# A change to a kernel

A Trainium2 kernel in raw Bass. Each change is traced through the code before it is run; then its result is given, and at the end why.

## The inputs

From the reference program:

~~~python
kernel_name = 'mk_gnn_resnorm_d2_gnn_r8_43d098'
~~~

The reference program's inputs, by name, type and shape:

~~~text
x: float32 [6250, 128]
src: int32 [100000]
dst: int32 [100000]
edge_attr_64: float32 [100000, 64]
edge_weight: float32 [100000]
L0_gnn_Wm: float32 [257, 128]
L0_gnn_bm: float32 [128]
L0_gnn_W1: float32 [256, 128]
L0_gnn_b1: float32 [128]
L0_gnn_W2: float32 [128, 128]
L0_gnn_b2: float32 [128]
L1_gnn_node_att_W: float32 [3, 128, 128]
L1_gnn_rel_att_W: float32 [3, 128, 128]
L1_gnn_rel_att_W1: float32 [3, 64, 128]
L1_gnn_rel_att_b1: float32 [3, 128]
L1_gnn_rel_att_W2: float32 [3, 128]
L1_gnn_rel_att_b2: float32 [3]
L1_gnn_node_fc_W: float32 [128, 128]
L1_gnn_node_fc_b: float32 [128]
L1_gnn_edge_fc_W: float32 [64, 64]
L1_gnn_edge_fc_b: float32 [64]
L1_gnn_out_fc_W: float32 [256, 128]
L1_gnn_out_fc_b: float32 [128]
L1_gnn_gate_W: float32 [128, 1]
L1_gnn_gate_b: float32 [1]
~~~

## The kernel

This version passes the check below. Parts that the changes do not touch are left out, as marked.

~~~python
from contextlib import ExitStack
import concourse.bass as bass
from concourse import mybir
F32 = mybir.dt.float32
I32 = mybir.dt.int32
BF16 = mybir.dt.bfloat16
F32R = mybir.dt.float32r
ALU = mybir.AluOpType
ACT = mybir.ActivationFunctionType
X = mybir.AxisListType.X
P = 128
N, E, D, DE, M = 6250, 100000, 128, 64, 3
# ... lines 13 to 16 left out
JP = JC * P
# ... lines 18 to 20 left out
NBLK = -(-N // P)
CB = 7
CN = CB * P
NCH = NBLK // CB
NP = NBLK * P
# ... lines 26 to 34 left out
class Count:
    def __init__(self, eng, sem, base=0):
        self.eng, self.sem, self.base, self.n = eng, sem, base, 0
    def add(self, ins):
        self.n += 1
        ins.then_inc(self.sem, 1)
        return self.n
    def wait(self, n=None):
        self.eng.wait_ge(self.sem, self.base + (self.n if n is None else n))
# ... lines 44 to 53 left out
def sems(nc, ctx, *names):
    return [ctx.enter_context(nc.semaphore(n)) for n in names]
def tensors(nc, ctx):
    def sb(name, shape, dt=F32):
        return ctx.enter_context(nc.sbuf_tensor(name, shape, dt))
    t = {}
    t["ident"] = sb("ident", [P, P])
# ... lines 61 to 69 left out
    t["has_n"] = sb("has_n", [P, NBLK])
    t["gate_n"] = sb("gate_n", [P, NBLK])
# ... lines 72 to 87 left out
def phase_tables(nc, t, i, d):
    with ExitStack() as ctx:
        (ld, ldw, cst, ch, stt, peS, peR, jr, peT, cpT, flat, back, pb, bcp, brow) = sems(
# ... lines 91 to 93 left out
        ldx = sems(nc, ctx, "a_x_even_loaded", "a_x_odd_loaded")
        bst = sems(nc, ctx, "a_b_even_stored", "a_b_odd_stored")
        ca = region(nc, ctx, "a_region", 12600)
# ... lines 97 to 130 left out
        bank = t["psum"]
        ident, ones = t["ident"], t["ones"]
        block = ctx.enter_context(nc.Block())
        NTR = 5
        @block.gpsimd
        def _(pool):
# ... lines 137 to 152 left out
            pool.wait_ge(ch, CH_TJ)
            for k in range(JC):
                pool.indirect_dma_start(job[:, k, :], None, d["tiles"],
                                        bass.IndirectOffsetOnAxis(t["tile_of_job"][:, k:k + 1], 0)).then_inc(jr, 16)
        @block.sync
        def _(sp):
# ... lines 159 to 166 left out
            for c in range(2):
                sp.dma_start(xr[c], i["xT"][:, c * CN:(c + 1) * CN]).then_inc(ldx[c % 2], 16)
            sp.dma_start(ww, i["Wm"][2 * D:2 * D + 1, :]).then_inc(ldw, 16)
            sp.wait_ge(ch, CH_REC)
# ... lines 171 to 175 left out
            for c in range(NCH):
                sp.wait_ge(bcp, c + 1)
                sp.dma_start(d["B"][c * CN:(c + 1) * CN, :].rearrange("(b p) f -> p b f", p=P),
                             v3(bo[c % 2], CB)).then_inc(bst[c % 2], 16)
                if c + 2 < NCH:
                    sp.wait_ge(pb, c + 1)
                    sp.dma_start(xr[c % 2], i["xT"][:, (c + 2) * CN:(c + 3) * CN]).then_inc(ldx[c % 2], 16)
            sp.wait_ge(ch, CH_FLAGS)
# ... lines 184 to 191 left out
            sp.wait_ge(ch, CH_BASE)
# ... lines 193 to 196 left out
            sp.wait_ge(bst[0], 16 * (NCH - NCH // 2))
            sp.wait_ge(bst[1], 16 * (NCH // 2))
# ... lines 199 to 265 left out
        def _(pe):
# ... lines 267 to 277 left out
            pe.wait_ge(ch, CH_KM)
# ... lines 279 to 281 left out
            pe.wait_ge(ch, CH_KM + 2)
# ... lines 283 to 289 left out
            pe.wait_ge(ch, CH_FLAGS)
            nc.tensor.matmul(bank[0][0:JC, 0:P], base, ident[:, :], start=True, stop=True).then_inc(peT, 1)
# ... lines 292 to 300 left out
        def _(act):
            for c in range(NCH):
                act.wait_ge(pb, c + 1)
                if c >= 2:
                    act.wait_ge(bst[c % 2], 16 * (c // 2))
                nc.scalar.activation(bo[c % 2][:, 0:4 * P], bank[4][:, :], ACT.Copy)
                nc.scalar.activation(bo[c % 2][:, 4 * P:CN], bank[5][:, 0:CN - 4 * P], ACT.Copy).then_inc(bcp, 1)
# ... lines 308 to 313 left out
    _, v = nc.values_load_multi_w_load_instructions(
        t["base_row"][0:1, bass.ds(it * IJ + q * GJ, GJ)], engines=[eng_type], min_val=0, max_val=N,
        skip_runtime_bounds_check_because="the table's entries are held to at most N when it is made")
# ... lines 317 to 319 left out
def gather_rows(nc, pool, t, table, idx, rows, idx_ready, slot_free, gathered, stored=None, ahead=False):
    nit = iterations(pool, t)
    def group(it, q):
        pool.wait_ge(idx_ready, it * NG + (q + 1))
        for sem, per in slot_free:
            pool.wait_ge(sem, it * (NG * per) + (q + 1) * per)
# ... lines 326 to 328 left out
        for j in range(GJ):
            s = q * GJ + j
            pool.indirect_dma_start(rows[:, s, :], None, table,
                                    bass.IndirectOffsetOnAxis(idx[:, s:s + 1], 0)).then_inc(gathered[q], 16)
# ... lines 333 to 337 left out
def phase_layer0(nc, t, i, d):
    with ExitStack() as ctx:
        (wld, pre, pre2, zero, idxr, p1, scd, t2, ehd, st, ex, acd, es, tm, ra, rd, dt, gc, hp, ch) = sems(
# ... lines 341 to 344 left out
        gat = sems(nc, ctx, *[f"b_gathered{q}" for q in range(NG)])
        rl = sems(nc, ctx, *[f"b_resets_loaded{q}" for q in range(NG)])
        wl = sems(nc, ctx, *[f"b_weights_row_loaded{q}" for q in range(NG)])
        el = sems(nc, ctx, *[f"b_edge_features_loaded{q}" for q in range(NG)])
        gst = sems(nc, ctx, *[f"b_gates_stored{q}" for q in range(2)])
        wfr = ctx.enter_context(nc.sbuf_tensor("b_wf", [P, 2 * M * P], F32R))
        ear = [ctx.enter_context(nc.sbuf_tensor(f"b_ea{q}", [P, GJ * P], F32R)) for q in range(2)]
        ca = region(nc, ctx, "b_region", 10800)
# ... lines 353 to 371 left out
        bank = t["psum"]
        p1b, p2b, p3b, tb, gb = bank[0:2], bank[2], bank[3], bank[4:7], bank[7]
        ident, ones = t["ident"], t["ones"]
        P3 = [p3b[:, h * 256:h * 256 + 256].rearrange("p (a j w) -> p a j w", a=2, j=GJ) for h in range(2)]
        block = ctx.enter_context(nc.Block())
        CREDIT = NG
        @block.gpsimd
        def _(pool):
            for n, (s, per) in enumerate([(scd, 1), (p1, 1), (t2, 1), (ex, 1), (st, 1), (acd, GJ), (rd, 1), (dt, 1),
                                          (ra, 2), (tm, M), (gc, 1), (es, 1), (gst[0], 4), (gst[1], 4)]):
                nc.gpsimd.memset(start[:, n:n + 1], 0.0).then_inc(s, per * CREDIT)
            gather_rows(nc, pool, t, d["B"], idx, rows, idxr, [(p1, 1)], gat, ahead=True)
        @block.sync
        def _(sp):
            sp.dma_start(weT[:, 0:DE], i["weT"]).then_inc(wld, 16)
            sp.dma_start(weT[:, DE:2 * DE], i["weT"]).then_inc(wld, 16)
            sp.dma_start(w1.rearrange("d (m f) -> d m f", m=M), i["w1"].rearrange("m d f -> d m f")).then_inc(wld, 16)
            sp.dma_start(be, i["be"]).then_inc(wld, 16)
            sp.dma_start(b1, i["b1T"]).then_inc(wld, 16)
            sp.dma_start(w2, i["w2T"]).then_inc(wld, 16)
            sp.wait_ge(zero, 2)
            sp.dma_start(ww9[0:9, :], d["ww9"]).then_inc(wld, 16)
            nit = iterations(sp, t)
            def load(it, q):
# ... lines 396 to 398 left out
                hold(sp)
                sp.dma_start(rst[s], d["reset"][bass.ds(at, G4)].partition_broadcast(P)).then_inc(rl[s], 16)
                sp.wait_ge(p1, it * NG + (q + 1))
                hold(sp)
                sp.dma_start(w9[s][0:9, :], d["w9"][:, bass.ds(at, G4)]).then_inc(wl[s], 16)
                sp.wait_ge(es, it * NG + (q + 1))
                hold(sp)
                for half in range(2):
                    sp.dma_start(ea[s][half * DE:(half + 1) * DE, :],
                                 i["eaT"][bass.ds(it * NG + q, 1), :, :].rearrange("a d e -> (a d) e")
# ... lines 409 to 411 left out
            with sp.Fori(0, nit) as it:
                for q in range(NG):
                    load(it, q + 2)
                    sp.wait_ge(gc, it * NG + (q + 1 + CREDIT))
                    hold(sp)
                    store_gates(sp, d, gout[q % 2], it * NG + q, gst[q % 2])
            sp.wait_ge(wld, 7 * 16)
            sp.wait_ge(rl[1], nit * 16 + 16)
            sp.wait_ge(wl[1], nit * 16 + 16)
            hold(sp)
            sp.wait_ge(el[1], nit * 32 + 32)
            hold(sp)
            for n in range(2):
                sp.wait_ge(gst[n], nit * 32 + 16)
            hold(sp)
        @block.tensor
        def _(pe):
            pe.wait_ge(wld, 7 * 16)
# ... lines 430 to 435 left out
            def rows_in(it, q):
# ... lines 437 to 442 left out
                for j in range(GJ):
                    last = nc.tensor.matmul(b[:, j * P:(j + 1) * P], rows[:, s * GJ + j, :], ident[:, :],
# ... lines 445 to 456 left out
            def rows_back(it, q):
                pe.wait_ge(scd, it * NG + (q + 1 + CREDIT))
                pe.wait_ge(st, it * NG + (q + CREDIT))
                for j in range(GJ):
                    last = nc.tensor.transpose(p2b[:, j * P:(j + 1) * P], scan[q % 2][:, j * P:(j + 1) * P],
                                               ident[:, :])
# ... lines 463 to 483 left out
            with pe.Fori(0, nit) as it:
# ... lines 485 to 491 left out
        def _(act):
# ... lines 493 to 500 left out
            def copy_back(it, q):
                act.wait_ge(t2, it * NG + (q + 1 + CREDIT))
                act.wait_ge(ex, it * NG + (q - 2 + 1 + CREDIT))
                nc.scalar.activation(back[q % 2], p2b[:, :], ACT.Copy).then_inc(st, 1)
            relus(0, 0)
            copy_back(0, 0)
            with act.Fori(0, nit) as it:
                for q in range(NG):
# ... lines 509 to 511 left out
                    for j in range(GJ):
                        act.wait_ge(acd, it * (NG * GJ) + ((q + CREDIT) * GJ + j))
                        nc.scalar.activation(t["acc"][:, 0:2, bass.ds(base[j], W)], P3[q % 2][:, :, j, :],
                                             ACT.Copy).then_inc(acd, 1)
                    copy_back(it, q + 1)
        @block.vector
        def _(dve):
            c = Count(dve, ch)
# ... lines 520 to 538 left out
            def ahead(it, q):
# ... lines 540 to 556 left out
                rel = t["end_col"][:, bass.ds(col, GJ)].unsqueeze(2).to_broadcast([P, GJ, W])
# ... lines 558 to 562 left out
                hold(dve)
                nc.vector.tensor_copy(idx[:, s * GJ:(s + 1) * GJ],
                                      t["src_col"][:, bass.ds(col + IJ, GJ)]).then_inc(idxr, 1)
# ... lines 566 to 570 left out
            with dve.Fori(0, nit) as it:
# ... lines 572 to 576 left out
def hold(eng):
    eng.nop(nofuse=True)
def store_gates(sp, d, src, g, sem):
    sp.dma_start(d["gates"][bass.ds(g * GJ, GJ), :].rearrange("t (m e) -> m t e", m=M),
                 src[0:M * W:W, :].rearrange("m (t e) -> m t e", t=GJ)).then_inc(sem, 16)
def phase_softmax(nc, t, i, d, gates):
    heads = M if gates else 1
    with ExitStack() as ctx:
        (ld, gat, sg, tr, fs, cl, req, giv, xr, xd, ws, wl, tr2, tr2c, ch) = sems(
            nc, ctx, *[("c_" if gates else "e_") + n for n in (
                "loaded", "gathered", "sigmoid", "transposed", "flat_stored",
                "chunks_loaded", "carry_asked", "carry_given", "exp_asked", "exp_done", "weights_stored",
                "weights_loaded", "back_transposed", "back_copied", "chain")])
        ca = region(nc, ctx, "c_region" if gates else "e_region", 11400)
# ... lines 591 to 594 left out
        minrow = [ca(P, parts=1) for _ in range(3)]
        row = ca(P, parts=1)
        crow = ca(P + 1, parts=1)
# ... lines 598 to 607 left out
        bank = t["psum"]
        ident, ones = t["ident"], t["ones"]
# ... lines 610 to 612 left out
        block = ctx.enter_context(nc.Block())
        @block.gpsimd
        def _(pool):
            if gates:
                for k in range(JC):
                    pool.indirect_dma_start(jg[:, k, :, :].rearrange("p m e -> p (m e)"), None,
                                            d["gates"][0:TC * P, :],
                                            bass.IndirectOffsetOnAxis(t["tile_of_job"][:, k:k + 1], 0)
                                            ).then_inc(gat, 16)
        @block.sync
        def _(sp):
            sp.dma_start(valid, chunk(d["valid"])).then_inc(ld, 16)
            sp.dma_start(keep, chunk(d["keep"])).then_inc(ld, 16)
            sp.dma_start(stop, chunk(d["stop"])).then_inc(ld, 16)
            if gates:
                sp.dma_start(b2, i["b2"].partition_broadcast(P)).then_inc(ld, 16)
            for m in range(heads):
                sp.wait_ge(sg, m + 1)
                sp.dma_start(jrow(d["flat"][m, :]), rows[m]).then_inc(fs, 16)
            sp.wait_ge(fs, 16 * heads)
            for m in range(heads):
                sp.wait_ge(ws, m * 17)
                sp.dma_start(v, chunk(d["flat"][m, :])).then_inc(cl, 16)
                sp.wait_ge(ws, m * 17 + 1)
                sp.dma_start(chunk(d["wflat"][m, :]), e).then_inc(ws, 16)
            sp.wait_ge(ws, 17 * heads)
            for m in range(heads):
                sp.dma_start(out[m].rearrange("p (c e) -> p c e", e=P), jrow(d["wflat"][m, :])).then_inc(wl, 16)
        @block.scalar
        def _(act):
            if gates:
                act.wait_ge(gat, 16 * JC)
                act.wait_ge(ld, 64)
                for m in range(M):
                    nc.scalar.activation(rows[m], rows[m], ACT.Sigmoid, bias=b2[:, m:m + 1]).then_inc(sg, 1)
            for m in range(heads):
                act.wait_ge(xr, m + 1)
                nc.scalar.activation(e, e, ACT.Exp).then_inc(xd, 1)
        @block.tensor
        def _(pe):
            if not gates:
                for k in range(JC):
                    last = nc.tensor.transpose(bank[2 + k // 4][:, k % 4 * P:k % 4 * P + P],
                                               t["att_col"][:, k * P:(k + 1) * P], ident[:, :])
                last.then_inc(tr, 1)
            n = 0
            for k in range(3):
                n += 1
                pe.wait_ge(req, n)
                nc.tensor.matmul(bank[0][0:1, 0:P], mins[:, k:k + 1], ident[:, :], start=True, stop=True
                                 ).then_inc(giv, 1)
            for m in range(heads):
                for last_state, off in (fwd, bwd, fwd, bwd):
                    n += 1
                    pe.wait_ge(req, n)
                    nc.tensor.matmul(bank[0][0:1, 0:P], last_state, ident[:, :], start=True, stop=True
# ... lines 669 to 674 left out
            for m in range(heads):
                for half in range(2):
                    if m:
                        pe.wait_ge(tr2c, 2 * m - 1 + half)
                    for k in range(4):
                        last = nc.tensor.transpose(bank[2 + half][:, k * P:(k + 1) * P],
                                                   out[m][:, (half * 4 + k) * P:(half * 4 + k + 1) * P], ident[:, :])
                    last.then_inc(tr2, 1)
        @block.vector
        def _(dve):
            c = Count(dve, ch)
            asked = [0]
            def ask(ins):
# ... lines 688 to 699 left out
            for k, src in enumerate((reset, keep, go)):
                ask(nc.vector.tensor_reduce(mins[:, k:k + 1], src, X, ALU.min))
                c.link(nc.vector.tensor_copy(minrow[k], bank[0][0:1, 0:P]))
            def carried(last, through, op0, op1, init, back):
                c.wait()
                ask(nc.vector.memset(crow, init))
                c.link(nc.vector.tensor_copy(row, bank[0][0:1, 0:P]))
                if back:
                    ask(nc.vector.tensor_tensor_scan(crow[:, 0:P][:, ::-1], through[:, ::-1], row[:, ::-1], init,
                                                     op0, op1))
                else:
                    ask(nc.vector.tensor_tensor_scan(crow[:, 1:P + 1], through, row, init, op0, op1))
                c.link(nc.vector.tensor_copy(ccol, bank[1][:, 0:1]))
            def over(out_, keep_, x, minrow_, op0, op1, init):
                c.link(nc.vector.tensor_tensor_scan(out_, keep_, x, init, op0, op1))
                carried(out_, minrow_, op0, op1, init, False)
                c.link(nc.vector.tensor_tensor_scan(out_, keep_, x, ccol, op0, op1))
            def handed_back():
                c.link(nc.vector.tensor_tensor(f, f, stop, ALU.mult))
                c.link(nc.vector.tensor_tensor_scan(b[:, ::-1], go[:, ::-1], f[:, ::-1], 0.0, ALU.mult, ALU.add))
                carried(b, minrow[2], ALU.mult, ALU.add, 0.0, True)
                c.link(nc.vector.tensor_tensor_scan(b[:, ::-1], go[:, ::-1], f[:, ::-1], ccol, ALU.mult, ALU.add))
            for m in range(heads):
                dve.wait_ge(cl, 16 * (m + 1))
                c.link(nc.vector.tensor_tensor(v, v, valid, ALU.mult))
                c.link(nc.vector.tensor_tensor(v, v, never, ALU.add))
                over(f, reset, v, minrow[0], ALU.add, ALU.max, -BIG)
                handed_back()
                dve.wait_ge(ws, m * 17)
                nc.vector.tensor_tensor(e, v, b, ALU.subtract).then_inc(xr, 1)
                dve.wait_ge(xd, m + 1)
                c.link(nc.vector.tensor_tensor(e, e, valid, ALU.mult))
                over(f, keep, e, minrow[1], ALU.mult, ALU.add, 0.0)
                handed_back()
                c.link(nc.vector.tensor_scalar(b, b, 0.5, None, ALU.max))
                c.link(nc.vector.reciprocal(b, b))
                nc.vector.tensor_tensor(e, e, b, ALU.mult).then_inc(ws, 1)
            for m in range(heads):
                for half in range(2):
# ... lines 739 to 745 stand in the diff
    c.wait()
    c.link(v.tensor_scalar(mean, mean, 1.0 / D, None, ALU.mult))
    for (a, z), view in parts:
        c.add(v.tensor_tensor(cen[:, a:z, :], view, mean[:, a:z].unsqueeze(2).to_broadcast([P, z - a, D]),
                              ALU.subtract))
    c.wait()
    c.link(v.tensor_tensor(sq, cen, cen, ALU.mult))
# ... lines 753 to 758 stand in the diff
    return bank[:, 0:(z - a) * P].rearrange("p (b f) -> p b f", f=P)
def phase_nodes0(nc, t, i, d):
    with ExitStack() as ctx:
        (wld, xl, sA, sF, sH, sR, sO, ask, root, ln, sT, sTc, sh, shc, x1s, hst, eps_s, free, ch) = sems(
# ... lines 763 to 776 stand in the diff
        start = ca(4)
        bank = t["psum"]
# ... lines 779 to 789 stand in the diff
                             (fc, i["fc"]), (bm, i["bm"]), (b1, i["b1"]), (fcb, i["fcb"]), (gw, i["gw"]),
# ... lines 791 to 799 stand in the diff
                sp.wait_ge(shc, c * 4 + 6)
                hold(sp)
# ... lines 802 to 813 stand in the diff
                pe.wait_ge(sF, c + 1)
                for h in range(2):
                    nc.tensor.matmul(bank[2 + h][:, 0:H], w1a, xT[:, h * H:(h + 1) * H], start=True, stop=False)
# ... lines 817 to 830 stand in the diff
                last.then_inc(sT, 1)
# ... lines 832 to 876 stand in the diff
                    at = it * CN + h * H
                    c.add(nc.vector.scalar_tensor_tensor(agg[:, h * H:(h + 1) * H], bank[h][:, 0:H], bm,
                                                         acc[:, 1, bass.ds(at, H)], ALU.add, ALU.mult))
                c.wait()
                c.add(nc.vector.tensor_tensor(agg[:, 0:H], agg[:, 0:H], acc[:, 0, bass.ds(it * CN, H)], ALU.add))
                c.add(nc.vector.tensor_tensor(agg[:, H:CN], agg[:, H:CN], acc[:, 0, bass.ds(it * CN + H, H)], ALU.add))
                c.wait()
# ... lines 884 to 898 stand in the diff
def phase_scores(nc, t, i, d):
    with ExitStack() as ctx:
        (zero, idxr, tp, hc, wbr, wbs, gw, amd, acd, ohs, ats) = sems(nc, ctx, *["d_" + n for n in (
            "zeroed", "idx_ready", "transposed", "columns_copied", "weights_built", "sums_done",
            "products_done", "products_masked", "windows_added", "one_hot", "scores_stored")])
        gat = sems(nc, ctx, *[f"d_gathered{q}" for q in range(NG)])
        sst = sems(nc, ctx, *[f"d_rows_stored{q}" for q in range(NG)])
        ca = region(nc, ctx, "d_region", 9000)
        G4 = GJ * P
        rows = ca(IJ * P).rearrange("p (s f) -> p s f", f=P)
        idx = ca(IJ, I32)
        hs = [ca(G4) for _ in range(2)]
        oh = [ca(GJ * W).rearrange("p (j w) -> p j w", j=GJ) for _ in range(2)]
        wb = [ca(GJ * M * W).rearrange("p (j m w) -> p j m w", j=GJ, m=M) for _ in range(2)]
        am = [ca(GJ * W).rearrange("p (j w) -> p j w", j=GJ) for _ in range(2)]
        start = ca(16)
        bank = t["psum"]
        tb, sb, pb = bank[0:2], bank[2:4], bank[4:6]
        acc = t["acc"]
        block = ctx.enter_context(nc.Block())
        CREDIT = NG
        @block.gpsimd
        def _(pool):
            for n, (s, per) in enumerate([(tp, 1), (hc, 1), (wbr, 1), (wbs, 1), (gw, 1), (amd, 1), (acd, GJ), (ats, 1)] + [(s, 4) for s in sst]):
                nc.gpsimd.memset(start[:, n:n + 1], 0.0).then_inc(s, per * CREDIT)
            gather_rows(nc, pool, t, d["h"], idx, rows, idxr, [(tp, 1), (wbs, 1)], gat, sst)
        @block.sync
        def _(sp):
            nit = iterations(sp, t)
            with sp.Fori(0, nit) as it:
                for q in range(NG):
                    sp.wait_ge(gat[q], it * 64 + 64)
                    hold(sp)
                    sp.dma_start(d["hsp"][bass.ds(it * NG + q, 1), :, :].rearrange("a p n -> (a p) n"),
                                 rows[:, q * GJ:(q + 1) * GJ, :].rearrange("p s f -> p (s f)")).then_inc(sst[q], 16)
            for q in range(NG):
                sp.wait_ge(sst[q], nit * 16 + 16)
            hold(sp)
        @block.tensor
        def _(pe):
            nit = iterations(pe, t)
            with pe.Fori(0, nit) as it:
                for q in range(NG):
# ... lines 942 to 945 left out
                    for j in range(GJ):
                        last = nc.tensor.transpose(tb[q % 2][:, j * P:(j + 1) * P], rows[:, q * GJ + j, :],
                                                   t["ident"][:, :])
# ... lines 949 to 958 left out
                    for j in range(GJ):
                        last = nc.tensor.matmul(pb[q % 2][:, j * W:(j + 1) * W], hs[q % 2][:, j * P:(j + 1) * P],
                                                t["hT"][:, bass.ds(base[j], W)], start=True, stop=True)
                    last.then_inc(gw, 1)
        @block.scalar
        def _(act):
            nit = iterations(act, t)
            with act.Fori(0, nit) as it:
                for q in range(NG):
                    act.wait_ge(tp, it * NG + (q + 1 + CREDIT))
                    act.wait_ge(gw, it * NG + (q - 2 + 1 + CREDIT))
                    nc.scalar.activation(hs[q % 2], tb[q % 2][:, :], ACT.Copy).then_inc(hc, 1)
        @block.vector
        def _(dve):
# ... lines 973 to 976 left out
            def weights(it, q):
# ... lines 978 to 983 left out
                nc.vector.tensor_tensor(
                    wb[q % 2], oh[q % 2].unsqueeze(2).to_broadcast([P, GJ, M, W]),
                    t["gate_col"][:, :, bass.ds(col, GJ)].rearrange("p m j -> p j m").unsqueeze(3)
# ... lines 987 to 989 left out
            with dve.Fori(0, nit) as it:
                for q in range(NG):
# ... lines 992 to 996 left out
                    hold(dve)
                    nc.vector.tensor_copy(idx[:, q * GJ:(q + 1) * GJ],
                                          t["src_col"][:, bass.ds(col + IJ, GJ)]).then_inc(idxr, 1)
                    dve.wait_ge(wbs, g + (q + 1 + CREDIT))
                    for j in range(GJ):
                        dve.wait_ge(acd, it * (NG * GJ) + ((q + CREDIT) * GJ + j))
                        w = acc[:, 1:1 + M, bass.ds(base[j], W)]
                        nc.vector.tensor_tensor(w, w, sb[q % 2][:, j * M * W:(j + 1) * M * W].rearrange(
                            "p (m w) -> p m w", m=M), ALU.add).then_inc(acd, 1)
                    dve.wait_ge(gw, g + (q + 1 + CREDIT))
# ... lines 1007 to 1010 left out
                    nc.vector.reduce_sum(t["att_col"][:, bass.ds(col, GJ)], am[q % 2], X).then_inc(ats, 1)
def phase_sums(nc, t, i, d):
    with ExitStack() as ctx:
        (ohs, war, ws, wc, wt, acd, zero) = sems(
            nc, ctx, "f_one_hot", "f_weights_built", "f_sums_done", "f_sums_copied", "f_sums_transposed",
            "f_windows_added", "f_zeroed")
        ld = sems(nc, ctx, *[f"f_rows_loaded{q}" for q in range(NG)])
        ca = region(nc, ctx, "f_region", 6000)
# ... lines 1019 to 1024 left out
        bank = t["psum"]
        into = [t["acc"][:, 0, :], t["hT"][:, :]]
        block = ctx.enter_context(nc.Block())
        CREDIT = NG
        @block.sync
        def _(sp):
            nit = iterations(sp, t)
            with sp.Fori(0, nit) as it:
                for q in range(NG):
                    sp.wait_ge(ws, it * NG + (q + 1))
                    hold(sp)
                    sp.dma_start(rows[q], d["hsp"][bass.ds(it * NG + q, 1), :, :].rearrange("a p n -> (a p) n")
                                 ).then_inc(ld[q], 16)
            sp.wait_ge(ws, nit * NG + 1)
            hold(sp)
            sp.dma_start(rows[0], d["hsp"][0, :, :]).then_inc(ld[0], 16)
        @block.tensor
        def _(pe):
            nit = iterations(pe, t)
            def sum_rows(it, q):
                pe.wait_ge(ld[q % NG], it * 16 + 16 * (q // NG + 1))
                pe.wait_ge(war, it * NG + (q + 1 + CREDIT))
                pe.wait_ge(wc, it * NG + (q - 2 + 1 + CREDIT))
                for j in range(GJ):
                    last = nc.tensor.matmul(bank[q % 2][j * W:(j + 1) * W, 0:P], wa[q % NG][:, j, :],
                                            rows[q % NG][:, j * P:(j + 1) * P], start=True, stop=True)
                last.then_inc(ws, 1)
            sum_rows(0, 0)
            with pe.Fori(0, nit) as it:
                for q in range(NG):
                    g = it * NG
                    sum_rows(it, q + 1)
                    pe.wait_ge(wc, g + (q + 1 + CREDIT))
                    pe.wait_ge(acd, it * (NG * GJ) + (q - 2 + 1 + CREDIT) * GJ)
                    nc.tensor.transpose(bank[2 + q % 2][:, 0:P], sums[q % 2], t["ident"][:, :]).then_inc(wt, 1)
        @block.scalar
        def _(act):
            nit = iterations(act, t)
            with act.Fori(0, nit) as it:
                for q in range(NG):
                    act.wait_ge(ws, it * NG + (q + 1 + CREDIT))
                    act.wait_ge(wt, it * NG + (q - 2 + 1 + CREDIT))
                    nc.scalar.activation(sums[q % 2], bank[q % 2][:, 0:P], ACT.Copy).then_inc(wc, 1)
        @block.gpsimd
        def _(pool):
            for n, (s, per) in enumerate([(ohs, 1), (war, 1), (ws, 1), (wc, 1), (wt, 1), (acd, GJ)]):
                nc.gpsimd.memset(start[:, n:n + 1], 0.0).then_inc(s, per * CREDIT)
            nit = iterations(pool, t)
            def weights(it, q):
                pool.wait_ge(ohs, it * NG + (q + 1 + CREDIT))
                pool.wait_ge(ws, it * NG + (q - NG + 1 + CREDIT))
                nc.gpsimd.tensor_tensor(
                    wa[q % NG], oh[q % NG],
                    t["att_col"][:, bass.ds(it * IJ + q * GJ, GJ)].unsqueeze(2).to_broadcast([P, GJ, W]),
                    ALU.mult).then_inc(war, 1)
            weights(0, 0)
            with pool.Fori(0, nit) as it:
                for q in range(NG):
                    weights(it, q + 1)
        @block.vector
        def _(dve):
            nc.vector.memset(t["hT"][:, :], 0.0).then_inc(zero, 1)
            dve.wait_ge(zero, 1)
            for q in range(2):
                one_hot(nc, t, t["rel_col"], q * GJ, oh[q]).then_inc(ohs, 1)
            nit = iterations(dve, t)
            with dve.Fori(0, nit) as it:
                for q in range(NG):
                    base = group_bases(nc, t, mybir.EngineType.DVE, it, q)
                    dve.wait_ge(war, it * NG + (q - 2 + 1 + CREDIT))
                    one_hot(nc, t, t["rel_col"], it * IJ + (q + 2) * GJ, oh[(q + 2) % NG]).then_inc(ohs, 1)
                    dve.wait_ge(wt, it * NG + (q + 1 + CREDIT))
                    for j in range(GJ):
                        dve.wait_ge(acd, it * (NG * GJ) + ((q + CREDIT) * GJ + j - 1))
                        w = into[j % 2][:, bass.ds(base[j], W)]
                        nc.vector.tensor_tensor(w, w, bank[2 + q % 2][:, j * W:(j + 1) * W], ALU.add).then_inc(acd, 1)
def phase_nodes1(nc, t, i, d, out):
    with ExitStack() as ctx:
        (wld, wp, wc, gs, cf, hl, xl, su, sr, sT, su_v, mx, mxc, ask, root, ln, ost, eps_s, ch) = sems(
            nc, ctx, *["g_" + n for n in (
                "weights_loaded", "weight_products", "weights_copied", "gate", "coefficients", "h_loaded", "x1_loaded",
                "out_product", "relu", "transposed", "transposed_read", "rest_mixed", "rest_chain", "root_asked",
                "root_done", "normed", "stored", "eps", "chain")])
        ca = region(nc, ctx, "g_region", 12600)
# ... lines 1109 to 1111 left out
        ob, gb, eps = ca(1), ca(1), ca(1)
        gate, cu, chh, cx = (ca(NBLK) for _ in range(4))
        u = ca(CN)
        c3 = lambda: ca(CN).rearrange("p (b f) -> p b f", f=P)
        h, x1, v, cen, sq, y = (c3() for _ in range(6))
        rest = [c3() for _ in range(1)][0]
        mean, std = ca(CB), ca(CB)
        start = ca(5)
        bank = t["psum"]
        ident = t["ident"]
        acc = t["acc"]
        H = CN // 2
        block = ctx.enter_context(nc.Block())
        @block.sync
        def _(sp):
            for dst, src in ((att.rearrange("p (m f) -> p m f", m=M), i["attT"].rearrange("m j d -> j m d")),
                             (rel.rearrange("p (m f) -> p m f", m=M), i["relT"].rearrange("m j d -> j m d")),
                             (o1, i["outW"][0:D, :]), (o2, i["outW"][D:2 * D, :]), (ob, i["outb"]),
                             (gb, i["gb"].partition_broadcast(P))):
                sp.dma_start(dst, src).then_inc(wld, 16)
            with sp.Fori(0, NCH) as c:
                sp.wait_ge(mx, c + 1)
                hold(sp)
                sp.dma_start(h, d["h"][bass.ds(c * CN, CN), :].rearrange("(b p) f -> p b f", p=P)).then_inc(hl, 16)
                sp.dma_start(x1, d["x1"][bass.ds(c * CN, CN), :].rearrange("(b p) f -> p b f", p=P)).then_inc(xl, 16)
                sp.wait_ge(ln, c + 1)
                hold(sp)
                sp.dma_start(out[bass.ds(c * CN, CN), :].rearrange("(b p) f -> p b f", p=P), y).then_inc(ost, 16)
            sp.wait_ge(ost, 16 * NCH + 16)
        @block.tensor
        def _(pe):
            pe.wait_ge(wld, 6 * 16)
# ... lines 1144 to 1150 left out
            with pe.Fori(0, NCH) as c:
                pe.wait_ge(sr, c + 1)
                for s in range(2):
                    nc.tensor.matmul(bank[1 + s][:, 0:H], w[0], t["hT"][:, bass.ds(c * CN + s * H, H)],
                                     start=True, stop=False)
                    for k in range(1 + M):
                        last = nc.tensor.matmul(bank[1 + s][:, 0:H], w[k], acc[:, k, bass.ds(c * CN + s * H, H)],
# ... lines 1158 to 1161 left out
                for s, (a, z) in enumerate(HALVES):
                    for k in range(a, z):
                        last = nc.tensor.transpose(bank[3 + s][:, (k - a) * P:(k - a + 1) * P], u[:, k * P:(k + 1) * P],
                                                   ident[:, :])
                last.then_inc(sT, 1)
        @block.scalar
        def _(act):
            act.wait_ge(wld, 6 * 16)
            nc.scalar.activation(gate, t["gate_n"][:, :], ACT.Sigmoid, bias=gb).then_inc(gs, 1)
            act.wait_ge(wp, 1)
            for k in range(1 + M):
                nc.scalar.activation(w[k], bank[0][:, k * P:(k + 1) * P], ACT.Copy, scale=1.0 / 3.0).then_inc(wc, 1)
            act.wait_ge(eps_s, 1)
            with act.Fori(0, NCH) as c:
                act.wait_ge(su, c + 1)
                act.wait_ge(sT, c + 1)
                nc.scalar.activation(u[:, 0:H], bank[1][:, 0:H], ACT.Relu, bias=ob)
                nc.scalar.activation(u[:, H:CN], bank[2][:, 0:H], ACT.Relu, bias=ob).then_inc(sr, 1)
                act.wait_ge(ask, c + 1)
                nc.scalar.activation(std, std, ACT.Sqrt, bias=eps, scale=1.0 / D).then_inc(root, 1)
        @block.gpsimd
        def _(pool):
            for n, (s, per) in enumerate([(mx, 1), (sr, 1), (sT, 1), (su_v, 1), (ost, 16)]):
                nc.gpsimd.memset(start[:, n:n + 1], 0.0).then_inc(s, per)
            pool.wait_ge(cf, 1)
            with pool.Fori(0, NCH) as c:
                cc = Count(pool, mxc, c * 2)
                pool.wait_ge(hl, c * 16 + 16)
                pool.wait_ge(xl, c * 16 + 16)
                pool.wait_ge(su_v, c + 1)
                cc.add(nc.gpsimd.tensor_tensor(rest, h, chh[:, bass.ds(c * CB, CB)].unsqueeze(2)
                                               .to_broadcast([P, CB, P]), ALU.mult))
                cc.add(nc.gpsimd.tensor_tensor(x1, x1, cx[:, bass.ds(c * CB, CB)].unsqueeze(2)
                                               .to_broadcast([P, CB, P]), ALU.mult))
                cc.wait()
                nc.gpsimd.tensor_tensor(rest, rest, x1, ALU.add).then_inc(mx, 1)
        @block.vector
        def _(dve):
            nc.vector.memset(eps, EPS).then_inc(eps_s, 1)
            dve.wait_ge(gs, 1)
            c0 = Count(dve, ch)
            c0.link(nc.vector.tensor_tensor(cu, gate, t["has_n"][:, :], ALU.mult))
# ... lines 1204 to 1206 left out
            nc.vector.memset(mean, 0.0).then_inc(cf, 1)
            PRE, PER = 3, 2 + 5
            with dve.Fori(0, NCH) as it:
                c = Count(dve, ch, it * PER + PRE)
                dve.wait_ge(sT, it + 2)
                dve.wait_ge(mx, it + 2)
                for s, (a, z) in enumerate(HALVES):
                    c.add(nc.vector.tensor_tensor(v[:, a:z, :], blocks_view(bank[3 + s], a, z),
                                                  cu[:, bass.ds(it * CB + a, z - a)].unsqueeze(2)
# ... lines 1216 to 1220 left out
                layer_norm(c, ask, root, it + 1, [((0, CB), v)], mean, cen, sq, std, y).then_inc(ln, 1)
                assert c.n == PER
def build(nc, i, out):
    def dram(name, shape, dt=F32):
        return nc.dram_tensor("d_" + name, shape, dt).ap()
    d = dict(tiles=dram("tiles", [TC * P, TW]), B=dram("src_product", [NP, P]),
# ... lines 1227 to 1230 left out
             x1=dram("x1", [NP, P]), h=dram("h", [NP, P]), hsp=dram("rows", [JP // GJ, P, GJ * P]))
# ... lines 1232 to 1241 left out
def kernel(x, src, dst, edge_attr_64, edge_weight, L0_gnn_Wm, L0_gnn_bm, L0_gnn_W1, L0_gnn_b1, L0_gnn_W2, L0_gnn_b2,
# ... lines 1243 to 1253 left out
    arrays = dict(
# ... lines 1255 to 1257 left out
        xT=a(np.concatenate([a(x), np.zeros((NP - N, D), f32)]).T),
# ... lines 1259 to 1262 left out
        fc=a(L1_gnn_node_fc_W), fcb=col(L1_gnn_node_fc_b), fcbrow=row(L1_gnn_node_fc_b),
        attT=a(np.asarray(L1_gnn_node_att_W).transpose(0, 2, 1)),
        relT=a(np.asarray(L1_gnn_rel_att_W).transpose(0, 2, 1)),
        outW=a(L1_gnn_out_fc_W), outb=col(L1_gnn_out_fc_b), gw=a(L1_gnn_gate_W), gb=a(L1_gnn_gate_b))
# ... lines 1267 to 1272 left out
~~~

## The check

Each version is built for the chip and then run in the instruction-level simulator with its race detector on. The run must end, and the outputs must be finite and agree with the reference within bounds. A version can fail by a data race, a semaphore race, a deadlock, NaN or inf, wrong values, a read of memory that it has not written, or a refusal by the build. The simulator fills memory that was never written with NaN and refuses most reads of bytes that still belong to an earlier tile. The race detector takes semaphore waits and drains, with what follows from them, as order. Queue order serves between TensorE's matmuls and transposes, except in the row-tile case below; on another engine it does not order a compute instruction's write after an earlier compute instruction's read, whatever the distance. It also counts as data races, when nothing orders them, two engines on one PSUM bank and 32-partition quadrant, reads included; two matmuls from different row tiles of one tiling mode into one bank and quadrant; and two Pool instructions in which different Q7 cores both read or both write the same 16 partitions, the cores being counted from each operand's start partition. A wait on an engine's compute instruction covers its earlier compute instructions. Most reads of SBUF or PSUM bytes last written under another tensor's name are refused, padding included.

## Change 1, to the kernel above

~~~diff
--- before.py
+++ after.py
@@ -739,7 +739,7 @@
                     dve.wait_ge(tr2, 2 * m + half + 1)
                     dst = t["gate_col"][:, m, :] if gates else t["att_col"][:, :]
                     nc.vector.tensor_copy(dst[:, half * 512:half * 512 + 512], bank[2 + half][:, :]).then_inc(tr2c, 1)
-def layer_norm(c, act_ask, act_done, n, parts, mean, cen, sq, std, out):
+def layer_norm(c, act_ask, act_done, n, parts, mean, cen, sq, std, out, before_out=()):
     v = c.eng
     for (a, z), view in parts:
         c.add(v.reduce_sum(mean[:, a:z], view, X))
@@ -753,6 +753,8 @@
     v.reduce_sum(std, sq, X).then_inc(act_ask, 1)
     v.wait_ge(act_done, n)
     c.link(v.reciprocal(std, std))
+    for sem, value in before_out:
+        v.wait_ge(sem, value)
     return v.tensor_tensor(out, cen, std.unsqueeze(2).to_broadcast([P, CB, D]), ALU.mult)
 HALVES = [(0, 4), (4, CB)]
 def blocks_view(bank, a, z):
@@ -763,14 +765,13 @@
             nc, ctx, *["n_" + n for n in (
                 "weights_loaded", "x_loaded", "dst_part", "agg_full", "hidden", "relu", "out", "root_asked",
                 "root_done", "normed", "x1_transposed", "x1_copied", "h_products", "h_copied",
-                "x1_stored", "h_stored", "eps", "chunk_done", "chain")])
+                "x1_stored", "h_stored", "eps", "gates_copied", "chain")])
         ca = region(nc, ctx, "n_region", 12600)
         cb = Carve(t["acc"][:, 2:4, :].rearrange("p a b -> p (a b)"))
         wd, w1a, w1b, w2, fc = (ca(P) for _ in range(5))
         bm, b1, fcb, gw, eps = (ca(1) for _ in range(5))
         b2r, fcbr = ca(P, parts=1), ca(P, parts=1)
         xT, agg, hid, x1T, hasc = (ca(CN) for _ in range(5))
-        c3 = lambda: ca(CN).rearrange("p (b f) -> p b f", f=P)
         d3 = lambda: cb(CN).rearrange("p (b f) -> p b f", f=P)
         cen, sq, x1, hrow = d3(), d3(), d3(), d3()
         mean, std = ca(CB), ca(CB)
@@ -779,11 +780,8 @@
         ident, ones = t["ident"], t["ones"]
         acc = t["acc"]
         H = CN // 2
+        SIDE = (CB - 4) * P
         block = ctx.enter_context(nc.Block())
-        @block.gpsimd
-        def _(pool):
-            for n, (s, per) in enumerate([(free, 1), (hst, 16), (x1s, 16), (shc, 4)]):
-                nc.gpsimd.memset(start[:, n:n + 1], 0.0).then_inc(s, per)
         @block.sync
         def _(sp):
             for dst, src in ((wd, i["Wm"][0:D, :]), (w1a, i["W1"][0:D, :]), (w1b, i["W1"][D:2 * D, :]), (w2, i["W2"]),
@@ -791,9 +789,6 @@
                              (b2r, i["b2row"]), (fcbr, i["fcbrow"])):
                 sp.dma_start(dst, src).then_inc(wld, 16)
             with sp.Fori(0, NCH) as c:
-                sp.wait_ge(free, c + 1)
-                hold(sp)
-                sp.dma_start(xT, i["xT"][:, bass.ds(c * CN, CN)]).then_inc(xl, 16)
                 sp.wait_ge(ln, c + 1)
                 hold(sp)
                 sp.dma_start(d["x1"][bass.ds(c * CN, CN), :].rearrange("(b p) f -> p b f", p=P), x1).then_inc(x1s, 16)
@@ -802,12 +797,21 @@
                 sp.dma_start(d["h"][bass.ds(c * CN, CN), :].rearrange("(b p) f -> p b f", p=P), hrow).then_inc(hst, 16)
             sp.wait_ge(x1s, 16 * NCH + 16)
             sp.wait_ge(hst, 16 * NCH + 16)
+        @block.gpsimd
+        def _(pool):
+            for n, (s, per) in enumerate([(free, 1), (hst, 16), (x1s, 16), (shc, 4)]):
+                nc.gpsimd.memset(start[:, n:n + 1], 0.0).then_inc(s, per)
+            pool.dma_start(xT, i["xT"][:, 0:CN]).then_inc(xl, 16)
+            with pool.Fori(0, NCH - 1) as c:
+                pool.wait_ge(sO, c + 1)
+                hold(pool)
+                pool.dma_start(xT, i["xT"][:, bass.ds(c * CN + CN, CN)]).then_inc(xl, 16)
         @block.tensor
         def _(pe):
             pe.wait_ge(wld, 11 * 16)
-            with pe.Fori(0, NCH) as c:
+            def first(c):
                 pe.wait_ge(xl, c * 16 + 16)
-                pe.wait_ge(shc, c * 4 + 4)
+                pe.wait_ge(shc, c * 4)
                 for h in range(2):
                     last = nc.tensor.matmul(bank[h][:, 0:H], wd, xT[:, h * H:(h + 1) * H], start=True, stop=True)
                 last.then_inc(sA, 1)
@@ -817,14 +821,21 @@
                     last = nc.tensor.matmul(bank[2 + h][:, 0:H], w1b, agg[:, h * H:(h + 1) * H], start=False, stop=True)
                 last.then_inc(sH, 1)
                 pe.wait_ge(sR, c + 1)
+                pe.wait_ge(ask, c)
                 for h, (a, z) in enumerate(HALVES):
                     for k in range(a, z):
                         o = bank[4 + h][:, (k - a) * P:(k - a + 1) * P]
                         nc.tensor.matmul(o, hid[:, k * P:(k + 1) * P], w2, start=True, stop=False)
                         nc.tensor.matmul(o, ones[0:1, :], b2r, start=False, stop=False)
-                        last = nc.tensor.matmul(o, xT[:, k * P:(k + 1) * P], ident[:, :], start=False, stop=True)
+                        nc.tensor.matmul(o, xT[:, k * P:(k + 1) * P], ident[:, :], start=False, stop=True)
+                for k in range(CB):
+                    last = nc.tensor.matmul(bank[5][:, SIDE + k:SIDE + k + 1], hasc[:, k * P:(k + 1) * P],
+                                            ident[:, 0:1], start=True, stop=True)
                 last.then_inc(sO, 1)
+            def second(c):
                 pe.wait_ge(ln, c + 1)
+                pe.wait_ge(shc, c * 4 + 4)
+                pe.wait_ge(free, c + 1)
                 for h, (a, z) in enumerate(HALVES):
                     for k in range(a, z):
                         last = nc.tensor.transpose(bank[6 + h][:, (k - a) * P:(k - a + 1) * P], x1[:, k, :], ident[:, :])
@@ -832,45 +843,63 @@
                 pe.wait_ge(sTc, c + 1)
                 for h, (a, z) in enumerate(HALVES):
                     for k in range(a, z):
-                        o = bank[4 + h][:, (k - a) * P:(k - a + 1) * P]
+                        o = bank[6 + h][:, (k - a) * P:(k - a + 1) * P]
                         nc.tensor.matmul(o, x1T[:, k * P:(k + 1) * P], fc, start=True, stop=False)
                         nc.tensor.matmul(o, ones[0:1, :], fcbr, start=False, stop=True)
+                for k in range(CB):
+                    nc.tensor.matmul(bank[7][:, SIDE + k:SIDE + k + 1], x1T[:, k * P:(k + 1) * P], gw,
+                                     start=True, stop=True)
                 for h in range(2):
-                    nc.tensor.matmul(bank[h][:, 0:H], fc, x1T[:, h * H:(h + 1) * H], start=True, stop=True)
-                for k in range(CB):
-                    nc.tensor.matmul(bank[2][:, k:k + 1], x1T[:, k * P:(k + 1) * P], gw, start=True, stop=True)
-                    last = nc.tensor.matmul(bank[3][:, k:k + 1], hasc[:, k * P:(k + 1) * P], ident[:, 0:1],
-                                            start=True, stop=True)
+                    last = nc.tensor.matmul(bank[h][:, 0:H], fc, x1T[:, h * H:(h + 1) * H], start=True, stop=True)
                 last.then_inc(sh, 1)
+            pe.wait_ge(ask, 1)
+            first(0)
+            with pe.Fori(0, NCH - 1) as c:
+                first(c + 1)
+                second(c)
+            second(NCH - 1)
         @block.scalar
         def _(act):
             act.wait_ge(wld, 11 * 16)
             act.wait_ge(eps_s, 2)
-            with act.Fori(0, NCH) as c:
+            def relu(c):
                 act.wait_ge(sH, c + 1)
                 nc.scalar.activation(hid[:, 0:H], bank[2][:, 0:H], ACT.Relu, bias=b1)
                 nc.scalar.activation(hid[:, H:CN], bank[3][:, 0:H], ACT.Relu, bias=b1).then_inc(sR, 1)
-                act.wait_ge(ask, c + 1)
+            def square_root(c):
+                act.wait_ge(ask, c + 2)
                 nc.scalar.activation(std, std, ACT.Sqrt, bias=eps, scale=1.0 / D).then_inc(root, 1)
+            def copy_x1(c):
                 act.wait_ge(sT, c + 1)
                 for h, (a, z) in enumerate(HALVES):
                     last = nc.scalar.activation(x1T[:, a * P:z * P], bank[6 + h][:, 0:(z - a) * P], ACT.Copy)
                 last.then_inc(sTc, 1)
+            def copy_h(c):
                 act.wait_ge(sh, c + 1)
                 act.wait_ge(hst, c * 16 + 16)
                 hold(act)
                 for h, (a, z) in enumerate(HALVES):
-                    nc.scalar.activation(hrow[:, a:z, :], blocks_view(bank[4 + h], a, z), ACT.Copy).then_inc(shc, 1)
+                    nc.scalar.activation(hrow[:, a:z, :], blocks_view(bank[6 + h], a, z), ACT.Copy).then_inc(shc, 1)
                 for h in range(2):
                     nc.scalar.activation(t["hT"][:, bass.ds(c * CN + h * H, H)], bank[h][:, 0:H], ACT.Identity,
                                          bias=fcb).then_inc(shc, 1)
+            relu(0)
+            square_root(0)
+            with act.Fori(0, NCH - 1) as c:
+                relu(c + 1)
+                copy_x1(c)
+                square_root(c + 1)
+                copy_h(c)
+            copy_x1(NCH - 1)
+            copy_h(NCH - 1)
         @block.vector
         def _(dve):
             nc.vector.memset(eps, EPS).then_inc(eps_s, 1)
             nc.vector.memset(t["hT"][:, NP:ACCW], 0.0).then_inc(eps_s, 1)
+            nc.vector.memset(mean, 0.0).then_inc(ask, 1)
             dve.wait_ge(wld, 11 * 16)
-            PER = 2 + 2 + 7
-            with dve.Fori(0, NCH) as it:
+            PER = 2 + 2 + 7 + 1
+            def first(it):
                 c = Count(dve, ch, it * PER)
                 dve.wait_ge(sA, it + 1)
                 for h in range(2):
@@ -884,15 +913,23 @@
                 hold(dve)
                 nc.vector.tensor_copy(hasc, acc[:, 1, bass.ds(it * CN, CN)]).then_inc(sF, 1)
                 dve.wait_ge(sO, it + 1)
-                dve.wait_ge(x1s, it * 16 + 16)
-                layer_norm(c, ask, root, it + 1, [((a, z), blocks_view(bank[4 + h], a, z))
-                                                  for h, (a, z) in enumerate(HALVES)], mean, cen, sq, std, x1
-                           ).then_inc(ln, 1)
+                hold(dve)
+                c.add(nc.vector.tensor_copy(t["has_n"][:, bass.ds(it * CB, CB)], bank[5][:, SIDE:SIDE + CB]))
+                last = layer_norm(c, ask, root, it + 1, [((a, z), blocks_view(bank[4 + h], a, z))
+                                                         for h, (a, z) in enumerate(HALVES)], mean, cen, sq, std, x1,
+                                  before_out=[(x1s, it * 16 + 16), (sT, it)])
+                last.then_inc(ln, 1)
                 assert c.n == PER
+            def second(it):
                 dve.wait_ge(sh, it + 1)
                 hold(dve)
-                nc.vector.tensor_copy(t["gate_n"][:, bass.ds(it * CB, CB)], bank[2][:, 0:CB])
-                nc.vector.tensor_copy(t["has_n"][:, bass.ds(it * CB, CB)], bank[3][:, 0:CB]).then_inc(free, 1)
+                nc.vector.tensor_copy(t["gate_n"][:, bass.ds(it * CB, CB)], bank[7][:, SIDE:SIDE + CB]
+                                      ).then_inc(free, 1)
+            first(0)
+            with dve.Fori(0, NCH - 1) as c:
+                first(c + 1)
+                second(c)
+            second(NCH - 1)
 def one_hot(nc, t, table, col, out):
     rel = table[:, bass.ds(col, GJ)].unsqueeze(2).to_broadcast([P, GJ, W])
     return nc.vector.tensor_tensor(out, t["iota_w"][:, :, :], rel, ALU.is_equal)
~~~

### Trace

1. The diff, hunk by hunk.
- `layer_norm` gains `before_out`, waits placed before the write of `out`.
- Semaphore `free` is renamed; unused `c3` goes; `SIDE = (CB - 4) * P` = 384.
- The Pool block moves down and takes over the `xT` load (`xl`, gated by `sO`); the sync wait on `free` goes with the old load.
- PE splits into `first`/`second`, issued F(0), F(1), S(0), F(2), S(1), ..., F(6), S(5), S(6). `has` columns move to `bank[5][:, 384:391]`, `h` rows to banks 6/7, `gate` columns to `bank[7][:, 384:391]`. New waits: `shc >= c*4`, `ask >= c`, `ask >= 1`, `free >= c+1`.
- ACT splits into `relu`, `square_root`, `copy_x1`, `copy_h`; the root waits `ask >= c+2`.
- DVE gains a `memset(mean)` on `ask`, `PER` 12, a `has_n` copy inside `first`, a `gate_n` copy in `second`.

2. Counts. NBLK = 49, NCH = 7, CN = 896, H = 448. Credits: `free` 1, `hst` 16, `x1s` 16, `shc` 4, `ask` 1. After `copy_h(k)`, `shc` = 4k+8; its row copies give 4k+5 and 4k+6, its `hT` copies 4k+7 and 4k+8. After the variance reduce of chunk k, `ask` = k+2. After DVE `second(k)`, `free` = k+2. `PER` rises by one for the one new `c.add`, so the assert holds.

3. Operands. HALVES[1] is blocks 4..6, columns 0:384 of banks 5 and 7; the side columns 384:391 are disjoint and inside 512. The side matmuls use `start=True` after every group in that bank has stopped. The Trainium skill, "PSUM — Partial Sum Buffer", states that a first matmul clears bits and not data, so the finished blocks survive. The Pool DMA is DRAM to SBUF with no cast, which is legal.

4. `xT`. The load of chunk c+1 waits `sO >= c+1`. The last matmul of F(c) increments `sO` and follows all `xT` readers, and a wait covers earlier PE instructions. F(c+1) waits `xl >= 16c+32`. The first load follows Pool memsets of `start`, other bytes. Each load is issued only after F(c) saw the previous complete, so `xl` is unambiguous.

5. Can the pipeline lock? PE F(1): `xl >= 32`, `shc >= 4` (credit), `sF >= 2` needs DVE first(1), which follows first(0). DVE first(0) needs `root >= 1`: ACT `relu(0)`, `square_root(0)` with `ask >= 2`, available. F(1) then waits `sR >= 2` from `relu(1)`, next on ACT. S(0) waits `ln >= 1`, `shc >= 4`, `free >= 1`, gives `sT` = 1. ACT `copy_x1(0)`, then `square_root(1)` needs `ask >= 3` from DVE first(1), which has `sO >= 2`. DVE then waits `x1s >= 32` (sync stored x1(0) after `ln >= 1`) and `sT >= 1`. F(2) waits `shc >= 8`, `copy_h(0)`, which needs `sh >= 1` and `hst >= 16` (credit). S(1) waits `free >= 2` from DVE second(0). S(6) waits `ln >= 7`, `shc >= 28` (`copy_h(5)`), `free >= 7` (second(5)). All are reachable; no cycle appears.

6. Banks 4/5. Does F(c) overwrite them while DVE still normalises chunk c-1? The printed wait `ask >= c` is one short: chunk c-1's reduce brings `ask` to c+1. But F(c) waited `sF >= c+1`, incremented by the `hasc` copy in DVE first(c), which is later on DVE than all of first(c-1), including the `has_n` copy. That wait closes it. The same wait orders `hasc`: written before `sF`, read in F(c) before `sO`, rewritten after DVE saw `sO >= c+1`.

7. `x1`, `x1T`, `hid`, `std`. `x1(it)` is written after `x1s >= 16it+16` and `sT >= it`, the transposes of chunk it-1. `copy_x1(c)` waits `sT >= c+1`, later on PE than S(c-1)'s readers of `x1T`. `relu(c)` waits `sH >= c+1`, after F(c-1)'s readers of `hid`; banks 2/3 are rewritten in F(c+1) after F(c) saw `sR >= c+1`. `std(c+1)` is written after DVE saw `root >= c+1`. The new `memset(mean)` reaches the first `reduce_sum` through `pe.wait_ge(ask, 1)`, then `sA`. All ordered.

8. Banks 0/1, now written by both halves. Writers in PE order for c = 0: F(1) `matmul(bank[h][:, 0:H], wd, xT...)`, then S(0) `matmul(bank[h][:, 0:H], fc, x1T...)`, then F(2). Is F(1)'s result read before S(0) overwrites? DVE reads it before `sF` = 2, which F(1) waited. Does F(2) overwrite before ACT reads S(0)'s? F(2) waits `shc >= 8`, the last `hT` copy of `copy_h(0)`. In general F(c) waits `4c` = 4(c-2)+8, and S(c-2) is the last `second` issued before it. For c = 6: `shc >= 24`, `copy_h(4)`. S(6) follows S(5) directly and waits `shc >= 28`, the end of `copy_h(5)`. Ordered.

9. Banks 6/7 against PE. S(c)'s transposes wait `shc >= 4c+4` (`copy_h(c-1)` done) and `free >= c+1` (DVE second(c-1) done). The `fc` matmuls into 6/7 wait `sTc >= c+1`. The writer side is covered.

10. Bank 7, two readers. After S(c) increments `sh`, ACT runs `act.wait_ge(sh, c + 1)`, `act.wait_ge(hst, ...)`, then `activation(hrow[:, a:z, :], blocks_view(bank[6 + h], a, z), ...)`, which for h = 1 reads `bank[7][:, 0:384]` on all 128 partitions. DVE runs `dve.wait_ge(sh, it + 1)` then `tensor_copy(t["gate_n"][...], bank[7][:, SIDE:SIDE + CB])`, also on all 128 partitions. Is either ordered before the other? In the passing code ACT read banks 4, 5, 0, 1 here and DVE read banks 2, 3, so no order was needed.
- ACT before DVE: second(0) follows first(1), whose latest knowledge of ACT is `root >= 2`, `square_root(1)`. On ACT that comes before `copy_h(0)`. `sA >= 2` and `sO >= 2` carry only `shc >= 4`, the credit; `sh >= 1` carries `sTc >= 1`. DVE never waits on `shc`.
- DVE before ACT: `copy_h(0)` knows DVE up to `ask >= 3`, the reduce inside first(1), which precedes second(0). `hst >= 16` is the credit. ACT never waits on `free`.
- Last trip: `copy_h(6)` and second(6) are both released by `sh >= 7` with nothing between them.
The Trainium skill, "PSUM — Partial Sum Buffer", states that a ScalarE read and a VectorE read of one bank and quadrant collide even on disjoint columns, and the check counts such a pair as a data race. The pair is unordered on every trip from c = 0.

11. Remaining places. Bank 5 is now read by DVE alone, since ACT left banks 4/5. On banks 0/1, DVE first(c) reads after `sA`, which carries `shc >= 4c`, so ACT's `copy_h(c-2)` is behind it; `copy_h(c-1)` follows S(c-1), after `sF >= c+1`. Sync's `h` store waits `shc >= c*4+6`, the two row copies, unchanged in meaning. No space grows.

12. Weighing. Counts, credits and liveness hold, and the short `ask` wait is covered by `sF`. One fault remains, independent of schedule: the unordered ACT and DVE reads of bank 7 in `copy_h(0)` and DVE `second(0)`. The run should stop there with a data race, a PSUM bank conflict.

Verdict before the run: it fails with a data race (chance of passing: 4 in 100).

### Result

The version failed with a data race.

~~~text
PsumBankConflict: PSUM bank conflict (core 0): Activation READ(bank7) and the earlier DVE READ(bank7) both use PSUM bank 7, partitions 0-31, and nothing orders them: the earlier instruction is DVE instruction #1796 and engine Activation is only synchronized with DVE instructions through #1793.
Prior Instruction I-2374 : DVE TensorCopy out=[dt.float32@gate_n_set:R[DVE_tmp_2379][[49, 128], [1, 7]]] in=[dt.float32@bank7_set+384:[[512, 128], [1, 7]]]  update:S[n_gates_copied]++1
Current Instruction I-2222 : ACT Activation out=[dt.float32@acc_set+15808:[[25216, 128], [1, 384]]] in=[dt.float32@bank7_set:[[512, 128], [1, 384]], 0, 1, 0] func=ActivationFunctionType.Copy  update:S[n_h_copied]++1
~~~

## Trying a fix

Step 10 found it: I-2374 is DVE's gate_n copy from bank7+384, instruction #1796, I-2222 the 384-column Activation copy into hrow; Activation knows DVE only through #1793. A repair can order the pair; a wait on shc reuses the count of the row copies.

~~~diff
--- before.py
+++ after.py
@@ -923,4 +923,5 @@
             def second(it):
                 dve.wait_ge(sh, it + 1)
+                dve.wait_ge(shc, it * 4 + 6)
                 hold(dve)
                 nc.vector.tensor_copy(t["gate_n"][:, bass.ds(it * CB, CB)], bank[7][:, SIDE:SIDE + CB]
~~~

With credit 4, shc reaches 4*it+6 once copy_h(it) has read bank 7, so the gate copy follows it on every trip, the last included. copy_h(it) needs sh and the previous h store, and square_root(it+1) before it needs only DVE first(it+1), already issued: no cycle. PE still waits for free before rewriting bank 7. The remaining risk is a second hidden fault in left-out lines or in the reordered pipeline. Chance of passing: 88 in 100.

The patched version passed the check.

The run confirms that the added wait orders the pair and that the pipeline still ends with right values; it was not run on a chip. The patch cures the fault: 4\*it+6 is the count of the row copy that reads bank 7, and the `hT` copies stay unwaited. It gives up the overlap of the `gate_n` copy with both row copies and, through `hst`, holds DVE's `second` behind the previous `h` store. No other printed place needs mending.

## Why change 1 failed

The deciding rule comes from the Trainium skill, "PSUM — Partial Sum Buffer": two engines on one bank and quadrant collide, read against read and disjoint columns included. Before the change these copies read different banks, ACT 4, 5, 0 and 1 and DVE 2 and 3. By that page a chip would raise `PSUM_COLLISION` and could read wrong data when the two reads overlap (not run).

The trace in hindsight. Step 10 decided it, and the message names its pair. Step 2 inferred the assert from `PER` rising by one, with `link` left out; the patched version passed that assert. It also keeps `pe.wait_ge(ask, c)` as it stands, so its pass agrees with step 6, where the `sF` wait closes the gap. The message does not say which trip; chunk 0 is likely.

To carry over. When a change repacks matmul outputs into spare columns of a PSUM bank, list the engines that read or write each bank and quadrant afterwards. A PE semaphore that releases two engines does not by itself order them with each other, and disjoint columns do not separate them.
